# A change to a kernel

A Trainium2 kernel in Tile for eight cores. Each change is traced through the code before it is run; then its result is given, and at the end why.

## The inputs

From the reference program:

~~~python
kernel_name = 'mk_macaron_d1_jaxref_r2_dce682'
~~~

The reference program's inputs, by name, type and shape, before any split over the cores:

~~~text
L0_attn_x: bfloat16 [2, 2048, 2048]
L0_attn_A_log: bfloat16 [2048, 16]
L0_attn_D: bfloat16 [2048]
L0_attn_x_proj_w: bfloat16 [96, 2048]
L0_attn_dt_proj_w: bfloat16 [2048, 64]
L0_attn_dt_proj_b: bfloat16 [2048]
L0_ffn_W_res: bfloat16 [16, 2048]
L0_ffn_W_pre: bfloat16 [4, 2048]
L0_ffn_W_post: bfloat16 [4, 2048]
L0_ffn_H_res_base: bfloat16 [4, 4]
L0_ffn_H_pre_base: bfloat16 [4]
L0_ffn_H_post_base: bfloat16 [4]
L0_ffn_gate: bfloat16 [1]
L0_ffn_W_branch: bfloat16 [512, 512]
~~~

## The kernel

This version passes the check below.

~~~python
from concourse import mybir
import concourse.bass as bass
from concourse.masks import make_identity
from concourse.libnrt import PhysicalAddress
from concourse.replica_groups import logical_to_physical_core_id
from concourse.kernels.custom_comms.operand import get_peer_info
ALU = mybir.AluOpType
AF = mybir.ActivationFunctionType
AX = mybir.AxisListType
bf = mybir.dt.bfloat16
f32 = mybir.dt.float32
GROUPS = [list(range(8))]
NCH = 4
TC = 512
EPS_LN = 1e-5
EPS_RMS = 1.1920929e-07
def input_shard_spec():
    q = ("core_b", "hbm")
    return {
        "L0_attn_A_log": (q, None),
        "L0_attn_D": (q,),
        "L0_attn_dt_proj_w": (q, None),
        "L0_attn_dt_proj_b": (q,),
    }
def kernel(tc, ins, outs):
    nc = tc.nc
    out = outs[0]
    x = ins["L0_attn_x"]
    pid = nc.sync.partition_id()
    from contextlib import ExitStack
    with ExitStack() as st:
        cst = st.enter_context(tc.sbuf_pool(name="cst", bufs=1))
        P1 = st.enter_context(tc.sbuf_pool(name="p1", bufs=1))
        P2 = st.enter_context(tc.sbuf_pool(name="p2", bufs=2))
        SM = st.enter_context(tc.sbuf_pool(name="sm", bufs=6))
        AT = st.enter_context(ExitStack())
        PA = AT.enter_context(tc.sbuf_pool(name="pa", bufs=1))
        PA2 = AT.enter_context(tc.sbuf_pool(name="pa2", bufs=2))
        PB = st.enter_context(tc.psum_pool(name="pb", bufs=2))
        PY = st.enter_context(tc.psum_pool(name="py", bufs=1))
        PM = st.enter_context(tc.psum_pool(name="pm", bufs=2))
        nc.scalar.preload_act_table_set("natural_log_exp_and_others")
        X = [P1.tile([128, 2048], bf, name=f"x{c}") for c in range(NCH)]
        def load_x(c):
            for b in range(2):
                nc.sync.dma_start(out=X[c][b * 64:(b + 1) * 64, :], in_=x[b, bass.ds(pid * 64 + c * TC, 64), :])
        load_x(0)
        idt = cst.tile([128, 128], bf, name="idt")
        make_identity(nc, idt[:])
        eps_ln = cst.tile([128, 1], f32, name="epsln")
        nc.vector.memset(eps_ln[:], EPS_LN)
        eps_rms = cst.tile([128, 1], f32, name="epsrms")
        nc.vector.memset(eps_rms[:], EPS_RMS)
        gate = cst.tile([128, 1], bf, name="gate")
        nc.sync.dma_start(out=gate[:], in_=ins["L0_ffn_gate"][:].partition_broadcast(128))
        base = cst.tile([128, 24], bf, name="base")
        nc.sync.dma_start(out=base[:, 0:16], in_=ins["L0_ffn_H_res_base"][:, :].flatten().partition_broadcast(128))
        nc.sync.dma_start(out=base[:, 16:20], in_=ins["L0_ffn_H_pre_base"][:].partition_broadcast(128))
        nc.sync.dma_start(out=base[:, 20:24], in_=ins["L0_ffn_H_post_base"][:].partition_broadcast(128))
        wcat = PA.tile([24, 2048], bf, name="wcat", tag="h", bufs=6)
        nc.sync.dma_start(out=wcat[0:16, :], in_=ins["L0_ffn_W_res"][:, :])
        nc.sync.dma_start(out=wcat[16:20, :], in_=ins["L0_ffn_W_pre"][:, :])
        nc.sync.dma_start(out=wcat[20:24, :], in_=ins["L0_ffn_W_post"][:, :])
        for c in range(1, NCH):
            load_x(c)
        xpw = PA.tile([96, 2048], bf, name="xpw", tag="h", bufs=6)
        nc.sync.dma_start(out=xpw[:], in_=ins["L0_attn_x_proj_w"][:, :])
        wb = cst.tile([128, 4, 512], bf, name="wb")
        nc.sync.dma_start(out=wb[:], in_=ins["L0_ffn_W_branch"][:, :].rearrange("(k p) n -> p k n", p=128))
        dtw = cst.tile([128, 4, 64], bf, name="dtw")
        nc.sync.dma_start(out=dtw[:], in_=ins["L0_attn_dt_proj_w"][:, :].rearrange("(j p) r -> p j r", p=128))
        alog = cst.tile([128, 4, 16], bf, name="alog")
        nc.sync.dma_start(out=alog[:], in_=ins["L0_attn_A_log"][:, :].rearrange("(j p) n -> p j n", p=128))
        dtb_b = cst.tile([128, 4], bf, name="dtb_b")
        nc.sync.dma_start(out=dtb_b[:], in_=ins["L0_attn_dt_proj_b"][:].rearrange("(j p) -> p j", p=128))
        dsk_b = cst.tile([128, 4], bf, name="dsk_b")
        nc.sync.dma_start(out=dsk_b[:], in_=ins["L0_attn_D"][:].rearrange("(j p) -> p j", p=128))
        gh = cst.tile([128, 1], f32, name="gh")
        gp = cst.tile([128, 1], f32, name="gp")
        gm = cst.tile([128, 1], f32, name="gm")
        nc.scalar.activation(gp[:], gate[:], AF.Abs)
        nc.scalar.activation(gp[:], gp[:], AF.Exp, scale=-1.0)
        nc.vector.tensor_scalar(gp[:], gp[:], 1.0, None, ALU.add)
        nc.vector.reciprocal(gp[:], gp[:])
        nc.vector.tensor_scalar(gm[:], gate[:], 0.0, None, ALU.is_ge)
        nc.vector.tensor_scalar(gh[:], gm[:], 1.0, -0.5, ALU.mult, ALU.add)
        nc.vector.tensor_scalar(gp[:], gp[:], -0.5, None, ALU.add)
        nc.vector.tensor_tensor(gh[:], gh[:], gp[:], ALU.mult)
        nc.vector.tensor_scalar(gh[:], gh[:], 0.25, None, ALU.add)
        g1 = cst.tile([128, 1], f32, name="g1")
        nc.vector.tensor_scalar(g1[:], gh[:], -1.0, 0.5, ALU.mult, ALU.add)
        eye = cst.tile([128, 16], f32, name="eye")
        nc.vector.memset(eye[:], 0.0)
        for i in range(4):
            nc.vector.tensor_copy(eye[:, i * 5:i * 5 + 1], g1[:])
        wT = cst.tile([128, 16, 24], bf, name="wT")
        xpT = cst.tile([128, 16, 96], bf, name="xpwT")
        dwT = cst.tile([64, 4, 128], bf, name="dwT")
        for k0 in range(0, 16, 8):
            ps = PM.tile([128, 8, 128], bf, name="pm")
            for k in range(8):
                nc.tensor.transpose(ps[:, k, 0:24], wcat[:, (k0 + k) * 128:(k0 + k + 1) * 128], idt[0:24, 0:24])
            nc.vector.tensor_copy(wT[:, k0:k0 + 8, :], ps[:, :, 0:24])
        diagD = cst.tile([128, 4, 128], bf, name="diagD")
        Aneg = cst.tile([128, 4, 16], f32, name="Aneg")
        def diag(dst, src, n):
            nc.gpsimd.affine_select(dst, src.unsqueeze(2).broadcast_to([128, n, 128]), pattern=[[0, n], [-1, 128]],
                                    compare_op=ALU.is_equal, fill=0.0, base=0, channel_multiplier=1)
        def setup_attn():
            for k0 in range(0, 16, 8):
                ps = PM.tile([128, 8, 128], bf, name="pm")
                for k in range(8):
                    nc.tensor.transpose(ps[:, k, 0:96], xpw[:, (k0 + k) * 128:(k0 + k + 1) * 128], idt[0:96, 0:96])
                nc.scalar.copy(xpT[:, k0:k0 + 8, :], ps[:, :, 0:96])
            ps = PM.tile([128, 8, 128], bf, name="pm")
            for j in range(4):
                nc.tensor.transpose(ps[0:64, j, :], dtw[:, j, :], idt[:])
            nc.scalar.copy(dwT[:], ps[0:64, 0:4, :])
            diag(diagD[:], dsk_b[:], 4)
            nc.scalar.activation(Aneg[:].rearrange("p a b -> p (a b)"), alog[:].rearrange("p a b -> p (a b)"), AF.Exp)
            nc.gpsimd.tensor_scalar(Aneg[:], Aneg[:], -1.0, None, ALU.mult)
        debt = {"act": 0.0, "pool": 0.0, "pe": 0.0}
        class Meter:
            def __init__(self, eng, key, fixed, rate):
                self.eng, self.key, self.fixed, self.rate = eng, key, fixed, rate
            def __getattr__(self, name):
                f = getattr(self.eng, name)
                def call(out, *args, **kw):
                    n = 1
                    for k in out.shape[1:]:
                        n *= k
                    debt[self.key] += self.fixed + self.rate * n
                    return f(out, *args, **kw)
                return call
        S = Meter(nc.scalar, "act", 0.06, 0.00095)
        G = Meter(nc.gpsimd, "pool", 0.1, 0.0021)
        T = Meter(nc.tensor, "pe", 0.0, 0.0005)
        def layernorm(xt, xn, r2, sums=None):
            lv = SM.tile([128, 1], f32, name="lv")
            rs = SM.tile([128, 1], f32, name="rs")
            nm = SM.tile([128, 1], f32, name="nm")
            if sums is None:
                bs = SM.tile([128, 4, 6], f32, name="bs")
                for k in range(4):
                    nc.vector.bn_stats(bs[:, k, :], xt[:, k * 512:(k + 1) * 512])
                    yield
                mv = SM.tile([128, 2], f32, name="mv")
                nc.vector.bn_aggr(mv[:], bs[:].rearrange("p a b -> p (a b)"))
                mean, var = mv[:, 0:1], mv[:, 1:2]
                yield
            else:
                ng = SM.tile([128, 1], f32, name="ng")
                ss = SM.tile([128, 1], f32, name="ss")
                vr = SM.tile([128, 1], f32, name="vr")
                sj = SM.tile([128, 4], f32, name="sj")
                S.activation(sj[:], sums[:], AF.Identity, scale=-1.0 / 2048, accum_out=ng[:])
                yield
                S.activation(xn[:], xt[:], AF.Square, bias=ng[:], accum_out=ss[:])
                yield
                S.activation(vr[:], ss[:], AF.Identity, scale=1.0 / 2048)
                var = vr[:]
            S.activation(lv[:], var, AF.Ln, bias=eps_ln[:])
            S.activation(rs[:], lv[:], AF.Exp, scale=-0.5)
            if r2 is not None:
                w = SM.tile([128, 1], f32, name="w")
                S.activation(w[:], lv[:], AF.Exp, scale=-1.0)
                S.activation(w[:], var, AF.Ln, bias=eps_rms[:], scale=w[:])
                S.activation(r2[:], w[:], AF.Exp, scale=-0.5)
            yield
            if sums is None:
                nc.vector.tensor_scalar(nm[:], mean, rs[:], -1.0, ALU.mult, ALU.mult)
                yield
                nc.vector.tensor_scalar(xn[:, 0:1024], xt[:, 0:1024], mean, rs[:], ALU.subtract, ALU.mult)
                S.activation(xn[:, 1024:2048], xt[:, 1024:2048], AF.Identity, bias=nm[:], scale=rs[:])
            else:
                S.activation(nm[:], ng[:], AF.Identity, scale=rs[:])
                S.activation(xn[:], xt[:], AF.Identity, bias=nm[:], scale=rs[:])
        def transpose_half(xn, h):
            ps = PM.tile([128, 8, 128], bf, name="pm")
            for k in range(8):
                T.transpose(ps[:, k, :], xn[:, (h * 8 + k) * 128:(h * 8 + k + 1) * 128], idt[:])
            return ps
        def ffn_pre(xt, xn, Z, i, mid=False, sums=None):
            r2 = SM.tile([128, 1], f32, name="r2")
            yield from layernorm(xt, xn, r2, sums)
            yield from wait(3)
            xT = PA.tile([128, 16, 128], bf, name="xT")
            for h in range(2):
                ps = transpose_half(xn, h)
                yield
                (S.copy if h or mid else nc.vector.tensor_copy)(xT[:, h * 8:(h + 1) * 8, :], ps[:])
                yield
            lg = PM.tile([128, 24], f32, name="pm")
            for k in range(16):
                T.matmul(lg[:], xT[:, k, :], wT[:, k, :], start=(k == 0), stop=(k == 15))
            yield
            nc.vector.scalar_tensor_tensor(Z[:, i, :], lg[:], r2[:], base[:], ALU.mult, ALU.add)
            yield
        def bc(ap, n):
            return ap.unsqueeze(2).broadcast_to([ap.shape[0], ap.shape[1], n])
        def rowv(t, T):
            return t[:].rearrange("p a (i j) -> p (a i) j", j=4)
        def colv(t, T):
            return t[:].rearrange("p a (i j) -> p a j i", j=4)
        def chain(Z, coefR, coefP, T, tag):
            v = nc.vector
            G = T * 4
            L = P1.tile([128, T, 16], f32, name=f"L{tag}")
            W = P1.tile([128, T, 16], f32, name=f"W{tag}")
            r = P1.tile([128, G], f32, name=f"r{tag}")
            cc = P1.tile([128, G], f32, name=f"c{tag}")
            s = P1.tile([128, G], f32, name=f"s{tag}")
            Sx = P1.tile([128, T, 8], f32, name=f"Sx{tag}")
            sm = P1.tile([128, T * 2], f32, name=f"smx{tag}")
            Sg = Sx[:].rearrange("p a (b n) -> p a b n", n=4)
            smb = sm[:].rearrange("p (a b) -> p a b", b=2)
            smB = smb.unsqueeze(3).broadcast_to([128, T, 2, 4])
            Zs = Z[:, :, 16:24].rearrange("p a (b n) -> p a b n", n=4)
            v.tensor_scalar(L[:], Z[:, :, 0:16], 10.0, None, ALU.mult)
            v.tensor_reduce(smb, Zs, AX.X, ALU.max)
            yield
            v.tensor_reduce(s[:], rowv(L, T), AX.X, ALU.max)
            v.tensor_tensor(Sg, Zs, smB, ALU.subtract)
            yield
            v.tensor_tensor(rowv(L, T), rowv(L, T), bc(s[:], 4), ALU.subtract)
            nc.scalar.activation(Sx[:], Sx[:], AF.Exp)
            yield
            nc.scalar.activation(W[:], L[:], AF.Exp)
            v.tensor_reduce(smb, Sg, AX.X, ALU.add)
            yield
            v.tensor_reduce(s[:], rowv(W, T), AX.X, ALU.add)
            v.reciprocal(sm[:], sm[:])
            yield
            nc.scalar.activation(s[:], s[:], AF.Ln)
            v.tensor_tensor(Sg, Sg, smB, ALU.mult)
            yield
            v.tensor_tensor(rowv(L, T), rowv(L, T), bc(s[:], 4), ALU.subtract)
            v.tensor_scalar(coefP[:, :, 0:4], Sx[:, :, 0:4], 1.0, None, ALU.mult)
            v.tensor_scalar(coefP[:, :, 4:8], Sx[:, :, 4:8], 0.5, None, ALU.mult)
            yield
            s4 = s[:].rearrange("p (a j) -> p a j", j=4)
            cb = cc[:].rearrange("p (a j) -> p a j", j=4)
            rb = r[:].rearrange("p (a j) -> p a j", j=4)
            def bcol(t3):
                return t3.unsqueeze(2).broadcast_to([128, T, 4, 4])
            def brow(t3):
                return t3.unsqueeze(2).broadcast_to([128, T, 4, 4])
            def m4(t):
                return t[:].rearrange("p a (i j) -> p a i j", j=4)
            v.tensor_reduce(s4, colv(L, T), AX.X, ALU.max)
            yield
            v.tensor_tensor(m4(L), m4(L), bcol(s4), ALU.subtract)
            yield
            nc.scalar.activation(W[:], L[:], AF.Exp)
            yield
            v.tensor_reduce(s4, colv(W, T), AX.X, ALU.add)
            yield
            nc.scalar.activation(s[:], s[:], AF.Ln)
            yield
            v.tensor_tensor(m4(L), m4(L), bcol(s4), ALU.subtract)
            yield
            FL = -42.0
            A = P1.tile([128, T, 16], f32, name=f"A{tag}")
            Lc = P1.tile([128, T, 16], f32, name=f"Lc{tag}")
            G = P1.tile([128, T, 16], f32, name=f"G{tag}")
            RR = P1.tile([128, T, 16], f32, name=f"RR{tag}")
            CR = P1.tile([128, T, 16], f32, name=f"CR{tag}")
            CE = P1.tile([128, T, 16], f32, name=f"CE{tag}")
            RE = P1.tile([128, T, 16], f32, name=f"RE{tag}")
            def fl(t):
                return t[:].rearrange("p a k -> p (a k)")
            def swap(t):
                return t[:].rearrange("p a (j i) -> p a i j", i=4)
            v.memset(RR[:], 0.0)
            v.memset(CR[:], 0.0)
            for it in range(49):
                if it == 0 or it == 25:
                    if it:
                        nc.scalar.activation(rb, m4(RE)[:, :, 0, :], AF.Ln)
                        nc.scalar.activation(cb, m4(CE)[:, :, 0, :], AF.Ln)
                        yield
                        v.tensor_tensor(rb, rb, m4(Lc)[:, :, :, 3], ALU.subtract)
                        v.tensor_tensor(cb, cb, m4(A)[:, :, 3, :], ALU.subtract)
                        yield
                        v.tensor_tensor(rowv(L, T), rowv(L, T), bc(r[:], 4), ALU.add)
                        yield
                        v.tensor_tensor(m4(L), m4(L), bcol(cb), ALU.add)
                        yield
                    v.tensor_scalar(Lc[:], L[:], FL, None, ALU.max)
                    yield
                    v.tensor_tensor(m4(A), m4(Lc), m4(Lc)[:, :, :, 3:4].broadcast_to([128, T, 4, 4]), ALU.subtract)
                    yield
                    v.tensor_tensor(m4(G), m4(A), m4(A)[:, :, 3:4, :].broadcast_to([128, T, 4, 4]), ALU.subtract)
                    nc.scalar.activation(m4(CE), m4(A)[:, :, 3:4, :].broadcast_to([128, T, 4, 4]), AF.Exp)
                    yield
                    v.tensor_tensor(m4(RR)[:, :, :, 1:4], m4(G)[:, :, :, 0:3], m4(G)[:, :, :, 1:4], ALU.subtract)
                    v.tensor_tensor(swap(CR)[:, :, 1:4, :], m4(G)[:, :, 0:3, :], m4(G)[:, :, 1:4, :], ALU.subtract)
                    yield
                    nc.scalar.activation(m4(RR)[:, :, :, 1:4], m4(RR)[:, :, :, 1:4], AF.Exp)
                    nc.scalar.activation(m4(CR)[:, :, :, 1:4], m4(CR)[:, :, :, 1:4], AF.Exp)
                    yield
                v.tensor_tensor_scan(fl(W), fl(RR), fl(CE), 0.0, ALU.mult, ALU.add)
                yield
                if T > 1:
                    v.reciprocal(rb, m4(W)[:, :, :, 3])
                    yield
                    v.tensor_copy(m4(RE), bcol(rb))
                else:
                    v.reciprocal(m4(RE), bcol(m4(W)[:, :, :, 3]))
                yield
                v.tensor_tensor_scan(fl(W), fl(CR), fl(RE), 0.0, ALU.mult, ALU.add)
                yield
                if T > 1:
                    v.reciprocal(cb, m4(W)[:, :, :, 3])
                    yield
                    v.tensor_copy(m4(CE), bcol(cb))
                else:
                    v.reciprocal(m4(CE), bcol(m4(W)[:, :, :, 3]))
                yield
            nc.scalar.activation(G[:], G[:], AF.Exp)
            v.tensor_tensor(m4(W), swap(RE), m4(CE), ALU.mult)
            yield
            v.tensor_tensor(W[:], W[:], G[:], ALU.mult)
            yield
            for a in range(T):
                v.scalar_tensor_tensor(coefR[:, a, :], W[:, a, :], gh[:], eye[:], ALU.mult, ALU.add)
            yield
        def together(*gens):
            gens = list(gens)
            while gens:
                for g in list(gens):
                    if next(g, gens) is gens:
                        gens.remove(g)
        def urgent(gen):
            while True:
                with tc.high_priority():
                    if next(gen, gen) is gen:
                        return
                yield
        YBR = {}
        def ffn_branch(k, xn, cp):
            dpre = P1.tile([128, 4, 128], bf, name="dpre")
            diag(dpre[:], cp[:, 0:4], 4)
            dpost = P1.tile([128, 4, 128], bf, name=f"dpost{k[1]}")
            diag(dpost[:], cp[:, 4:8], 4)
            pp = PM.tile([128, 4, 128], f32, name="pm")
            for cb in range(4):
                for n in range(4):
                    nc.tensor.matmul(pp[:, cb, :], xn[:, n * 512 + cb * 128:n * 512 + (cb + 1) * 128], dpre[:, n, :],
                                     start=(n == 0), stop=(n == 3))
            xp = P1.tile([128, 4, 128], bf, name="xpre")
            nc.scalar.copy(xp[:], pp[:])
            py = PM.tile([128, 512], f32, name="pm")
            for cb in range(4):
                nc.tensor.matmul(py[:], xp[:, cb, :], wb[:, cb, :], start=(cb == 0), stop=(cb == 3))
            y = P1.tile([128, 512], bf, name=f"ybr{k[1]}")
            nc.scalar.copy(y[:], py[:])
            YBR[k] = (dpost, y)
        def wait(n):
            for _ in range(n):
                yield
        def ffn_mix(k, xt, xn, cr, xo, sums=None):
            dpost, y = YBR[k]
            dgr = []
            for s in range(4):
                d = P2.tile([128, 4, 128], bf, name="dgr", bufs=4)
                diag(d[:], cr[:, s * 4:s * 4 + 4], 4)
                debt["pool"] += 0.6
                dgr.append(d)
            yield from wait(5)
            for s in range(4):
                po = PM.tile([128, 512], f32, name="pm")
                T.matmul(po[:], idt[:], xt[:, s * 512:(s + 1) * 512], start=True, stop=False)
                T.matmul(po[:], dpost[:, s, :], y[:], start=False, stop=False)
                for j in range(4):
                    T.matmul(po[:], dgr[s][:, j, :], xn[:, j * 512:(j + 1) * 512], start=False, stop=(j == 3))
                yield
                S.activation(xo[:, s * 512:(s + 1) * 512], po[:], AF.Identity,
                                     accum_out=None if sums is None else sums[:, s:s + 1])
                yield
        ASRC = [PA.tile([128, 8, 5, 64], bf, name=f"asrc{i}") for i in range(2)]
        zero = PA.tile([128, 2048], bf, name="zero", tag="h", bufs=6)
        nc.gpsimd.memset(zero[:], 0.0)
        for i in range(2):
            nc.gpsimd.memset(ASRC[i][96:128, :, 4, :], 0.0)
        REC, YSRC, YDST = [None] * NCH, [None] * NCH, [None] * NCH
        def attn_send(c, x1, mid, sums=None):
            xn = XN[c]
            yield from layernorm(x1, xn, None, sums)
            yield from wait(3)
            src = ASRC[c % 2]
            for h in range(2):
                ps = transpose_half(xn, h)
                yield
                for b in range(2):
                    (S.copy if b or mid else nc.vector.tensor_copy)(
                        src[:, b * 4 + h * 2:b * 4 + h * 2 + 2, 0:4, :],
                        ps[:].rearrange("p (q j) (b t) -> p q j b t", j=4, b=2)[:, :, :, b, :])
                yield
            px = PM.tile([96, 2, 64], f32, name="pm")
            for k in range(16):
                q, j = k // 4, k % 4
                T.matmul(px[:], xpT[:, k, :],
                                 src[:].rearrange("p (b q) j t -> p b q j t", b=2)[:, :, q, j, :], start=(k == 0), stop=(k == 15))
            yield
            for b in range(2):
                (S.copy if b or mid else nc.vector.tensor_copy)(
                    src[0:96, b * 4:b * 4 + 4, 4, :], px[:, b, :].unsqueeze(1).broadcast_to([96, 4, 64]))
            yield
            while c >= 2 and (c - 2, 3) not in PYT:
                yield
            rec = PA2.tile([128, 8, 5, 64], bf, name="arec")
            with tc.collective(replica_groups=GROUPS, shared_outs=[rec[:]], sems=1) as cc:
                (sem,) = cc.sems
                inc = cc.remote_dma_broadcast_einops(
                    rec[:].rearrange("p r j t -> p r (j t)"), src[:].rearrange("p r j t -> p r (j t)"),
                    remote_sem=sem, rearrange="R p S f -> S p R f")
                cc.wait_inc(sem, inc, acquire=[rec[:]])
            REC[c] = rec
            yield
        carry = cst.tile([128, 4, 16], bf, name="carry")
        CUR, PREP = {}, [None] * NCH
        GDONE = [0] * NCH
        DG = [nc.dram_tensor(f"dg{g}", [128 * 2049], bf) for g in range(4)]
        for g in range(4):
            nc.sync.dma_start(out=DG[g][0:128 * 2048].rearrange("(a e) -> a e", a=128), in_=zero[:])
            nc.sync.dma_start(out=DG[g][128 * 2048:128 * 2049].rearrange("(a e) -> a e", a=1), in_=zero[0:1, 0:128])
        def refill(c, g, Bt, cd):
            cb = PA.tile([128, 4, TC], bf, name=f"Cb{g}")
            nc.sync.dma_start(out=cb[:].rearrange("p n t -> p (n t)"),
                              in_=cd[4 * g:4 * g + 4, :].flatten().partition_broadcast(128))
            d = PA.tile([128, 4, 4, 128], bf, name=f"dgB{g}")
            if c == 0 and g == 0:
                diag(d[:].rearrange("p a n t -> p (a n) t"), Bt[:, g, :], 16)
            else:
                dg = DG[g]
                with nc.allow_non_contiguous_dma("diagonal"):
                    nc.sync.dma_start(
                        out=dg[:].rearrange("(a e) -> a e", e=2049)[:, 0:2048].rearrange("a (k b) -> a k b", b=128)[:, :, 0:1],
                        in_=Bt[:, g, :].unsqueeze(2))
                nc.sync.dma_start(out=d[:].rearrange("p a n t -> p (a n t)"),
                                  in_=dg[0:128 * 2048].rearrange("(a e) -> a e", a=128))
            cw = None
            if c:
                cw = PA.tile([128, 4, 4], bf, name=f"cw{g}")
                nc.gpsimd.tensor_tensor(cw[:], carry[:, :, g * 4:g * 4 + 4], A0[c][:, :, g * 4:g * 4 + 4], ALU.mult)
            CUR[c, g] = (cb, d, cw)
        def prep(c):
            rec = REC[c]
            cd = nc.dram_tensor(f"cd{c}", [16, TC], bf)
            nc.sync.dma_start(out=cd[:, :].rearrange("n (r t) -> n r t", r=8), in_=rec[80:96, :, 4, :])
            Bt = PA2.tile([128, 4, 16], bf, name="Bt")
            pt = PM.tile([128, 4, 96], bf, name="pm")
            for tb in range(4):
                for u in range(2):
                    nc.tensor.transpose(pt[u * 64:(u + 1) * 64, tb, :], rec[0:96, 2 * tb + u, 4, :], idt[0:96, 0:96])
            yield
            S.copy(Bt[:].rearrange("p g (b n) -> p g b n", n=4), pt[:, :, 64:80].rearrange("p b (g n) -> p g b n", n=4))
            yield
            dts, pds, azs, dtxs, pts = {}, {}, {}, {}, {}
            def dt_mm(j):
                pds[j] = PM.tile([128, TC], f32, name="pm")
                T.matmul(pds[j][:], dwT[:, j, :], rec[0:64, :, 4, :], start=True, stop=True)
            def dt_abs(j):
                azs[j] = PA.tile([128, TC], f32, name="az"), PA.tile([128, TC], f32, name="rz")
                S.activation(azs[j][0][:], pds[j][:], AF.Abs, bias=dtb[:, j:j + 1])
                S.activation(azs[j][1][:], pds[j][:], AF.Relu, bias=dtb[:, j:j + 1])
            def dt_ln(j):
                dt = dts[j] = PA.tile([128, TC], f32, name="dt", bufs=8)
                dtx = dtxs[j] = PA2.tile([128, TC], bf, name="dtx", bufs=4)
                az, rz = azs[j]
                S.activation(az[:], az[:], AF.Exp, scale=-1.0)
                S.activation(az[:], az[:], AF.Ln, bias=1.0)
                v = nc.vector if c == 0 and j == 0 else G
                v.tensor_tensor(dt[:], az[:], rz[:], ALU.add)
                v.tensor_tensor(dtx[:].rearrange("p (r t) -> p r t", r=8), dt[:].rearrange("p (r t) -> p r t", r=8),
                                rec[:, :, j, :], ALU.mult)
            def dtx_tr(j):
                pts[j] = PM.tile([128, 4, 128], bf, name="pm")
                for tb in range(4):
                    T.transpose(pts[j][:, tb, :], dtxs[j][:, tb * 128:(tb + 1) * 128], idt[:])
            def dtx_ev(j):
                dtxT = PA2.tile([128, 4, 128], bf, name="dtxT", bufs=8)
                S.copy(dtxT[:], pts[j][:])
                DT[c, j] = (dts[j], dtxT)
                if c:
                    if j == 0:
                        A0[c] = PA2.tile([128, 4, 16], f32, name="A0")
                    S.activation(A0[c][:, j, :], Aneg[:, j, :], AF.Exp, scale=dts[j][:, 0:1])
            if c == 0:
                refill(c, 0, Bt, cd)
                for j in range(4):
                    for f in (dt_mm, dt_abs, dt_ln, dtx_tr, dtx_ev):
                        f(j)
                        if f is not dt_abs:
                            yield
            else:
                plan = sorted(((3 * j + k, j, f) for j in range(4)
                               for k, f in ((0, dt_mm), (1, dt_abs), (2, dt_ln), (6, dtx_tr), (7, dtx_ev))),
                              key=lambda z: z[:2])
                for _, j, f in plan:
                    f(j)
                    yield
            for g in range(1 if c == 0 else 0, 4):
                while c and GDONE[c - 1] <= g:
                    yield
                refill(c, g, Bt, cd)
                yield
        DT, PYT, PEND, A0 = {}, {}, [], {}
        items = [(c, g, j) for c in range(NCH) for g in range(4) for j in range(4)]
        def flush():
            c, g, j, h = PEND.pop(0)
            if g == 0:
                PYT[c, j] = PY.tile([128, TC], f32, name=f"py{j}")
                nc.tensor.matmul(PYT[c, j][:], diagD[:, j, :], REC[c][:, :, j, :], start=True, stop=False)
            y = PYT[c, j]
            for m in range(4):
                nc.tensor.matmul(y[:], idt[:], h[:, m, :], start=False, stop=(g == 3 and m == 3))
            if g < 3:
                return
            if j == 0:
                YSRC[c] = PA2.tile([128, 8, 4, 64], bf, name="ysrc")
            nc.scalar.copy(YSRC[c][:, :, j, :], y[:].rearrange("p (r t) -> p r t", r=8))
            if j < 3:
                return
            ysrc = YSRC[c]
            ydst = PA.tile([128, 8, 4, 64], bf, name="ydst")
            with tc.collective(replica_groups=GROUPS, shared_outs=[ydst[:]], sems=1) as cc:
                (sem,) = cc.sems
                inc = cc.remote_dma_broadcast_einops(
                    ydst[:].rearrange("p r j t -> p r (j t)"), ysrc[:].rearrange("p r j t -> p r (j t)"),
                    remote_sem=sem, rearrange="R p S f -> S p R f")
                cc.wait_inc(sem, inc, acquire=[ydst[:]])
            YDST[c] = ydst
        def attention(c, pump):
            def need(d, k):
                for _ in range(200):
                    if k in d:
                        return d[k]
                    pump(True)
                assert False, k
            AQ = {}
            def expo(i):
                _, g, j = items[i // 4]
                dt, _ = need(DT, (c, j))
                a = PA.tile([128, TC], f32, name="a", bufs=8)
                nc.scalar.activation(a[:], dt[:], AF.Exp, scale=Aneg[:, j, g * 4 + i % 4:g * 4 + i % 4 + 1])
                AQ[i] = a
            nxt = i0 = c * 64
            for it in range(c * 16, c * 16 + 16):
                _, g, j = items[it]
                Cb, dgB, cw = need(CUR, (c, g))
                _, dtxT = need(DT, (c, j))
                h = PA.tile([128, 4, TC], bf, name="h", bufs=6)
                for m in range(4):
                    n = g * 4 + m
                    ahead = it * 4 + m + (6 if c or it >= 4 else 2)
                    while nxt <= min(ahead, i0 + 63):
                        expo(nxt)
                        nxt += 1
                    a = AQ.pop(it * 4 + m)
                    pb = PB.tile([128, TC], f32, name="pb")
                    for tb in range(4):
                        nc.tensor.matmul(pb[:, tb * 128:(tb + 1) * 128], dtxT[:, tb, :], dgB[:, tb, m, :], start=True,
                                         stop=(tb > 0 or c == 0))
                        if tb == 0 and c:
                            nc.tensor.matmul(pb[:, 0:1], idt[:], cw[:, j, m:m + 1], start=False, stop=True)
                    nc.vector.tensor_tensor_scan(h[:, m, :], a[:], pb[:], 0.0, ALU.mult, ALU.add)
                    pump()
                v = nc.vector if j == 3 and g >= 2 else nc.gpsimd
                if c < NCH - 1:
                    v.tensor_copy(carry[:, j, g * 4:g * 4 + 4], h[:, :, TC - 1])
                v.tensor_tensor(h[:], h[:], Cb[:], ALU.mult)
                PEND.append((c, g, j, h))
                if len(PEND) > 3:
                    flush()
                if j == 3:
                    GDONE[c] = g + 1
        def add_y(c, xt, sums):
            while YDST[c] is None:
                yield
            if c < NCH - 1:
                yield from wait(10)
            v5 = YDST[c][:].rearrange("p (b q) j t -> p b q j t", b=2)
            for q in range(4):
                ps = PM.tile([128, 512], f32, name="pm")
                T.matmul(ps[:], idt[:], xt[:, q * 512:(q + 1) * 512], start=True, stop=False)
                for j in range(4):
                    for b in range(2):
                        T.matmul(ps[b * 64:(b + 1) * 64, j * 128:(j + 1) * 128], v5[:, b, q, j, :], idt[:],
                                         start=False, stop=(j == 3))
                yield
                S.activation(xt[:, q * 512:(q + 1) * 512], ps[:], AF.Identity, accum_out=sums[:, q:q + 1])
                yield
        dtb = cst.tile([128, 4], f32, name="dtb")
        nc.vector.tensor_copy(dtb[:], dtb_b[:])
        def seq(*gens):
            for g in gens:
                yield from g() if callable(g) else g
        def run(gen):
            for _ in gen:
                pass
        XN = [P1.tile([128, 2048], bf, name=f"xn{c}") for c in range(NCH)]
        GRP = [(0, [0]), (1, [1, 2, 3])]
        def chain_tiles(tag, T):
            return (P1.tile([128, T, 24], f32, name=f"Z{tag}"), P1.tile([128, T, 16], f32, name=f"cR{tag}"),
                    P1.tile([128, T, 8], f32, name=f"cP{tag}"))
        ZA, ZB = chain_tiles("a", 1), chain_tiles("b", 3)
        run(urgent(ffn_pre(X[0], XN[0], ZA[0], 0)))
        together(urgent(chain(*ZA, 1, "s1")),
                 seq(*[ffn_pre(X[c], XN[c], ZB[0], c - 1, True) for c in range(1, 4)], chain(*ZB, 3, "s3")))
        setup_attn()
        zi = [(ZA, 0)] + [(ZB, c - 1) for c in range(1, NCH)]
        for c, (z, i) in enumerate(zi):
            ffn_branch((1, c), XN[c], z[2][:, i, :])
        def tok1(c):
            z, i = zi[c]
            sums = SM.tile([128, 4], f32, name="sums") if c else None
            yield from ffn_mix((1, c), X[c], XN[c], z[1][:, i, :], X[c], sums)
            yield from attn_send(c, X[c], c > 0, sums)
        with tc.high_priority():
            run(tok1(0))
        Z2 = [(chain_tiles("c", 2), [0, 1]), (chain_tiles("e", 1), [2]), (chain_tiles("d", 1), [3])]
        z2 = [(z, k.index(c)) for c in range(NCH) for z, k in Z2 if c in k]
        def tok2(c):
            sums = SM.tile([128, 4], f32, name="sums")
            yield from add_y(c, X[c], sums)
            yield from ffn_pre(X[c], XN[c], z2[c][0][0], z2[c][1], c < 3, sums)
        def preps():
            for c in range(NCH):
                while REC[c] is None:
                    yield
                if c:
                    yield from wait(8)
                yield from prep(c)
        streams = [preps(), seq(wait(10), tok1(1), tok1(2), tok1(3), tok2(0), tok2(1), tok2(2))]
        def pump(force=False):
            for k, v in (("act", 0.55), ("pool", 0.2), ("pe", 0.6)):
                debt[k] = max(0.0, debt[k] - v)
            for s in streams:
                if force or (debt["act"] < 0.8 and debt["pool"] < 3.0 and debt["pe"] < 2.0):
                    next(s, None)
        with tc.manual_schedule(engines={mybir.EngineType.PE, mybir.EngineType.Activation, mybir.EngineType.Pool,
                                         mybir.EngineType.DVE}):
            for c in range(NCH):
                attention(c, pump)
        while PEND:
            flush()
        for s in streams:
            run(s)
        together(urgent(seq(tok2(3), chain(*Z2[2][0], 1, "s1"))), chain(*Z2[0][0], 2, "s2"), chain(*Z2[1][0], 1, "s4"))
        AT.close()
        with tc.sbuf_pool(name="po", bufs=1, reuse_waits="tile") as PO:
            og = [PO.tile([128, 8, 2048], bf, name=f"og{c}") for c in range(NCH)]
            with tc.collective(replica_groups=GROUPS, shared_outs=[o[:] for o in og], sems=NCH) as cc:
                for c in range(NCH):
                    z, i = z2[c]
                    ffn_branch((2, c), XN[c], z[2][:, i, :])
                    run(ffn_mix((2, c), X[c], XN[c], z[1][:, i, :], X[c]))
                for c in range(NCH):
                    for arm in tc.SwitchCoreId([mybir.EngineType.Pool]):
                        r = arm.logical % 8
                        root = PhysicalAddress.from_phys(
                            logical_to_physical_core_id(arm.logical - r, arm.node_id_4), node_id=arm.node_id_4)
                        peer = get_peer_info(arm.pa, root)
                        cc.remote_dma(og[c][:, r, :], X[c][:], remote_sem=cc.sems[c], pid=peer.peer_pid,
                                      routing_id=peer.peer_routing_id, dma_engine_mask=peer.peer_dma_mask)
                        if r == 0:
                            srcs = [PhysicalAddress.from_phys(logical_to_physical_core_id(arm.logical + k, arm.node_id_4),
                                                              node_id=arm.node_id_4) for k in range(8)]
                            cc.wait_inc(cc.sems[c], sum(bin(get_peer_info(s, root).peer_dma_mask).count("1") for s in srcs),
                                        acquire=[og[c][:]])
                    with tc.If(pid == 0):
                        for b in range(2):
                            nc.sync.dma_start(
                                out=out[b, c * TC:(c + 1) * TC, :].rearrange("(r t) d -> t r d", r=8),
                                in_=og[c][b * 64:(b + 1) * 64, :, :])
~~~

## The check

Each version is built for the chip and then run in the instruction-level simulator with its race detector on. The run must end, and the outputs must be finite and agree with the reference within bounds. A version can fail by a data race, a semaphore race, a deadlock, NaN or inf, wrong values, a read of memory that it has not written, or a refusal by the build. The simulator fills memory that was never written with NaN and refuses most reads of bytes that still belong to an earlier tile. Tile gives a tile its slot at its first write; tiles of one tag take their slots in the order in which the code first writes them, while other ready work may be reordered; a deadlock over slots is found when the kernel is built.

## Change 1, to the kernel above

~~~diff
--- before.py
+++ after.py
@@ -471,9 +471,8 @@
                 az, rz = azs[j]
                 S.activation(az[:], az[:], AF.Exp, scale=-1.0)
                 S.activation(az[:], az[:], AF.Ln, bias=1.0)
-                v = nc.vector if c == 0 and j == 0 else G
-                v.tensor_tensor(dt[:], az[:], rz[:], ALU.add)
-                v.tensor_tensor(dtx[:].rearrange("p (r t) -> p r t", r=8), dt[:].rearrange("p (r t) -> p r t", r=8),
+                G.tensor_tensor(dt[:], az[:], rz[:], ALU.add)
+                G.tensor_tensor(dtx[:].rearrange("p (r t) -> p r t", r=8), dt[:].rearrange("p (r t) -> p r t", r=8),
                                 rec[:, :, j, :], ALU.mult)
             def dtx_tr(j):
                 pts[j] = PM.tile([128, 4, 128], bf, name="pm")
@@ -489,11 +488,13 @@
                     S.activation(A0[c][:, j, :], Aneg[:, j, :], AF.Exp, scale=dts[j][:, 0:1])
             if c == 0:
                 refill(c, 0, Bt, cd)
-                for j in range(4):
-                    for f in (dt_mm, dt_abs, dt_ln, dtx_tr, dtx_ev):
+                for step in (((dt_mm, 0), (dt_abs, 0), (dt_ln, 0), (dt_mm, 1), (dtx_tr, 0), (dtx_ev, 0)),
+                             ((dt_abs, 1), (dt_ln, 1)), ((dt_mm, 2),), ((dt_abs, 2), (dt_ln, 2)),
+                             ((dtx_tr, 1), (dtx_ev, 1)), ((dt_mm, 3),), ((dt_abs, 3), (dt_ln, 3)), ((dtx_tr, 2), (dtx_ev, 2)),
+                             (), ((dtx_tr, 3), (dtx_ev, 3))):
+                    for f, j in step:
                         f(j)
-                        if f is not dt_abs:
-                            yield
+                    yield
             else:
                 plan = sorted(((3 * j + k, j, f) for j in range(4)
                                for k, f in ((0, dt_mm), (1, dt_abs), (2, dt_ln), (6, dtx_tr), (7, dtx_ev))),
@@ -622,23 +623,36 @@
             run(tok1(0))
         Z2 = [(chain_tiles("c", 2), [0, 1]), (chain_tiles("e", 1), [2]), (chain_tiles("d", 1), [3])]
         z2 = [(z, k.index(c)) for c in range(NCH) for z, k in Z2 if c in k]
+        ZREADY = []
         def tok2(c):
             sums = SM.tile([128, 4], f32, name="sums")
             yield from add_y(c, X[c], sums)
             yield from ffn_pre(X[c], XN[c], z2[c][0][0], z2[c][1], c < 3, sums)
+            if c == 1:
+                ZREADY.append(Z2[0][0][0])
         def preps():
             for c in range(NCH):
                 while REC[c] is None:
                     yield
                 if c:
                     yield from wait(8)
+                    LIM[0] = 2.5
                 yield from prep(c)
-        streams = [preps(), seq(wait(10), tok1(1), tok1(2), tok1(3), tok2(0), tok2(1), tok2(2))]
+        LIM = [9.0, 2.5, 9.0]
+        def lim(i, v):
+            LIM[i] = v
+            return iter(())
+        def chain_when(z, T, tag):
+            while z[0] not in ZREADY:
+                yield
+            yield from chain(*z, T, tag)
+        early = chain_when(Z2[0][0], 2, "s2")
+        streams = [preps(), seq(wait(14), tok1(1), lambda: lim(1, 0.8), tok1(2), tok1(3), tok2(0), tok2(1), tok2(2)), early]
         def pump(force=False):
             for k, v in (("act", 0.55), ("pool", 0.2), ("pe", 0.6)):
                 debt[k] = max(0.0, debt[k] - v)
-            for s in streams:
-                if force or (debt["act"] < 0.8 and debt["pool"] < 3.0 and debt["pe"] < 2.0):
+            for s, m in zip(streams, LIM):
+                if force and s is not early or debt["act"] < m and debt["pool"] < 2 * m + 2 and debt["pe"] < 4.0:
                     next(s, None)
         with tc.manual_schedule(engines={mybir.EngineType.PE, mybir.EngineType.Activation, mybir.EngineType.Pool,
                                          mybir.EngineType.DVE}):
@@ -646,9 +660,9 @@
                 attention(c, pump)
         while PEND:
             flush()
-        for s in streams:
+        for s in streams[:2]:
             run(s)
-        together(urgent(seq(tok2(3), chain(*Z2[2][0], 1, "s1"))), chain(*Z2[0][0], 2, "s2"), chain(*Z2[1][0], 1, "s4"))
+        together(urgent(seq(tok2(3), chain(*Z2[2][0], 1, "s1"))), early, chain(*Z2[1][0], 1, "s4"))
         AT.close()
         with tc.sbuf_pool(name="po", bufs=1, reuse_waits="tile") as PO:
             og = [PO.tile([128, 8, 2048], bf, name=f"og{c}") for c in range(NCH)]
~~~

### Trace

1. The diff, in order.
 - `dt_ln`: both adds and products now go to `G` for every (c, j). Tiles `dt`, `dtx`, `az`, `rz`, `rec`; debt key "pool".
 - `prep(0)`: a ten-entry step table replaces the plain loop. Tag `pm` (2 PSUM slots), `az`/`rz` (1 slot each).
 - `tok2`: appends Z of group "c" to `ZREADY` after c == 1.
 - `preps`/`LIM`/`lim`: per-stream limits; `wait(10)` becomes `wait(14)`.
 - `early`: chain "s2" becomes a third stream, pumped inside `manual_schedule`.
 - `pump`: new gate `debt["act"] < m and debt["pool"] < 2 * m + 2 and debt["pe"] < 4.0`.
 - Tail: `streams[:2]` are run, and `early` joins `together`.

2. `G.tensor_tensor(dt[:], az[:], rz[:], ALU.add)`: all operands are SBUF tiles, and `rec` is SBUF. The Trainium skill bars GpSimd from PSUM, and `pds` is read by `S.activation` alone. `G` inside `prep` is the Meter; the `G` of `chain` is local there. Legal.

3. Does the new c = 0 order lose a `pm` slot? First entry: pds0 takes A, `dt_abs(0)` frees it, pds1 takes B, pts0 takes A, `dtx_ev(0)` frees it. Entry 1 frees B. Later entries hold at most one tile over a yield. Stream 1 is still in `wait(14)`, because stream 0 has the looser limit (9 against 2.5) and finishes these entries on its twelfth step. The `az`/`rz` order also holds: every `dt_abs(j)` and its `dt_ln(j)` share an entry, before the next `dt_abs`.

4. Does every name precede its read? `dtx_tr(j)` follows `dt_ln(j)` for j = 0..3, and `DT[0, 0]` is set in the entry that follows `refill`. `LIM` is bound before any generator starts. `lambda: lim(1, 0.8)` is called by `seq` and returns an empty iterator. `z[0] not in ZREADY` compares the same object by identity. These work.

5. Can `early` read Z too soon, or be finished twice? `tok2(0)` precedes `tok2(1)` in one `seq`, and the append follows `ffn_pre`, so both Z rows are written. If the generator is exhausted, `together` removes it at once. Its "s2" tiles in P1 are those that the old tail call made. If `tok2(1)` is late, `run(streams[1])` completes it before `together`.

6. The gates move code in a fixed engine order, so the single-slot tags matter. `ydst = PA.tile(...)` has one slot. YDST[0] is read by `add_y(0)`, which stream 1 reaches only after `tok1(3)`. ydst of c = 1 is first written in `flush` of item 31, at the end of it = 34. Unlike `arec`, guarded by `while c >= 2 and (c - 2, 3) not in PYT`, nothing here waits for `add_y(0)`. Question: how late is `add_y(0)` emitted now?

7. Debt at the start of attention: the metered setup leaves act about 17.3, pool 2.4, pe 13. `prep(0)` adds act 11 and pool 4 × 2.35 = 9.4 (each Pool op costs 0.1 + 0.0021 × 512 = 1.175). About 13 forced pumps pass by it = 4. Act falls below 2.5 near natural pump 34, so `tok1(1)` starts near 36. Its 26 steps end near 61, which sets REC[1].

8. At it = 16, `need(CUR, (1, 0))` forces about 28 pumps: the remaining waits, two prep steps, 20 plan steps and a refill. Stream 1 moves with them: `tok1(2)` completes, and `tok1(3)` reaches about step 5. Pool debt is then about 2.0 + 9.4 + 2.4 − 5.6, near 8. REC[2] is set, and the limits are `LIM[0]` = 2.5 (pool below 7) and `LIM[1]` = 0.8 (pool below 3.6).

9. Middle trip, counting pumps from it = 16. Stream 0 resumes near pump 11, when act falls below 2.5: three refills, eight waits, then prep(2). The first `dt_ln` comes near pump 26 at pool about 3, lifting it to a little over 5, so stream 1's gate is open for only a step or two before that. The others follow near 29, 34 and 46, since stream 0 needs only pool below 7. Total to decay for stream 1: 8 + 9.4 − 3.6 = 13.8, at 0.2 a pump, or 69 pumps. Stream 1 makes almost no steps until then.

10. From pump 69, `tok1(3)` has about 21 steps and some act stalls, ending near 96. `add_y(0)` then has `wait(10)` and eight steps, so its last matmul is near pump 113, or it = 44. No `need` forces stream 1 in between: CUR[2, 0] is filled by it = 32.

11. What happens on the queues? If the ydst collective is issued from Pool, as the closing code's `SwitchCoreId([Pool])` suggests, Pool stops at it = 34 until the readers of YDST[0] finish. Item 35's product `v.tensor_tensor(h[:], h[:], Cb[:], ALU.mult)` is (2, 0, 3), so it is on Pool behind the collective. PE's `flush` of item 35 comes at the end of it = 38, about pump 92. PE would stop there, before the `add_y(0)` matmuls of it = 44. Pool then needs PE and PE needs Pool.

12. Checking the estimate against the old gate: there both streams shared act 0.8 and pool 3.0, so stream 1 stepped whenever stream 0 did. The same count puts its last `add_y(0)` matmul near pump 90 to 95, at the edge of 92. The hand count is therefore uncertain by several pumps, but the change delays stream 1 by about 20. The lowering of the ydst collective, including which queue holds its ready signal, is not printed.

13. Other slots: prep(2) cannot overrun `dt` (8) or `dtxT` (8), because prep(1) finishes only with GDONE[0] = 4. The `arec` guard is intact. `pm` with three holders likely only stalls PE until Act, or DVE for `lg`, evacuates: those instructions do not depend on the stalled matmul, but they must also not stand, in their engine's order, behind work that waits for PE.

14. Weighing: operands, names, the `pm` order at c = 0 and the early chain close by printed lines. The one open fault is the single `ydst` slot, where stream 0's looser pool limit starves stream 1 past the point at which PE needs Pool. It rests on an approximate count and on the collective sitting in Pool's order. The forecast is a slot deadlock found at build, with a pass as the strong alternative.

Verdict before the run: it deadlocks (chance of passing: 45 in 100).

### Result

The version deadlocked.

~~~text
concourse.bass_interp.DeadlockException: Deadlock detected!
Tile ydst_3418 (needed by I-3419, InstRemoteDMABroadcastHostgenTriggerAnt from kernel.py::529) is waiting for a slot of tag 'ydst' (without tag= or offset=, a tile's tag is its name) of pool 'pa' (bufs=1); all of that tag's slots are held by ydst_2553.
Tile a_3683 (needed by I-3684, InstActivation from kernel.py::548) is waiting for a slot of tag 'a' (without tag= or offset=, a tile's tag is its name) of pool 'pa' (bufs=8); all of that tag's slots are held by a_3547, a_3556, a_3583, a_3594, a_3612, a_3623, a_3658, a_3669.
If the tiles on a line above must be live at the same time, raise bufs= for their tag or give some of them another tag.
Core 0, ins I-3420, InstRegisterAlu from kernel.py::529 deadlocked waiting for instruction I-3419, InstRemoteDMABroadcastHostgenTriggerAnt from kernel.py::529 to start in instruction I-3420
Core 0, ins I-3421, InstRemoteDMABroadcastHostgenTriggerAnt from kernel.py::531 deadlocked waiting for instruction I-3419, InstRemoteDMABroadcastHostgenTriggerAnt from kernel.py::529 to complete in instruction I-3421
Core 0, ins I-3421, InstRemoteDMABroadcastHostgenTriggerAnt from kernel.py::531 deadlocked waiting for instruction I-3420, InstRegisterAlu from kernel.py::529 to start in instruction I-3421
Core 0, ins I-3422, InstRemoteWaitInc from kernel.py::534 deadlocked waiting for instruction I-3419, InstRemoteDMABroadcastHostgenTriggerAnt from kernel.py::529 to complete in instruction I-3422
Core 0, ins I-3422, InstRemoteWaitInc from kernel.py::534 deadlocked waiting for instruction I-3421, InstRemoteDMABroadcastHostgenTriggerAnt from kernel.py::531 to complete in instruction I-3422
Core 0, ins I-3470, InstTensorCopy from kernel.py::573 deadlocked waiting for instruction I-3422, InstRemoteWaitInc from kernel.py::534 to start in instruction I-3470
[cut]
~~~

## Trying a fix

Steps 10 and 11 found it: `ydst_3418` of c = 1 waits for `ydst_2553`, whose `add_y(0)` readers are emitted later; the I-3419 trigger blocks I-3470 behind it. The repair must emit `add_y(c - 1)` first, as `arec` is guarded, pumping both streams. The message is cut.

~~~diff
--- before.py
+++ after.py
@@ -509,4 +509,5 @@
                 yield
         DT, PYT, PEND, A0 = {}, {}, [], {}
+        YREAD = set()
         items = [(c, g, j) for c in range(NCH) for g in range(4) for j in range(4)]
         def flush():
@@ -526,4 +527,6 @@
                 return
             ysrc = YSRC[c]
+            while c and c - 1 not in YREAD:
+                pump(True)
             ydst = PA.tile([128, 8, 4, 64], bf, name="ydst")
             with tc.collective(replica_groups=GROUPS, shared_outs=[ydst[:]], sems=1) as cc:
@@ -594,4 +597,5 @@
                 S.activation(xt[:, q * 512:(q + 1) * 512], ps[:], AF.Identity, accum_out=sums[:, q:q + 1])
                 yield
+            YREAD.add(c)
         dtb = cst.tile([128, 4], f32, name="dtb")
         nc.vector.tensor_copy(dtb[:], dtb_b[:])
~~~

Every reader of the old `ydst` is now emitted before the next trigger, so Pool waits only for earlier work. The loop ends: `YDST[c - 1]` and `PYT[c, 3]` exist by then. Both streams move together, so a `pm` tile held by `prep` is evacuated first. No space is added. The risk is the burst of forced steps, which may expose another order fault on `pm` or in the early chain. Chance of passing: 82 in 100.

The patched version passed the check.

The run confirms that emitting `add_y(c - 1)` before the next `ydst` trigger closes the deadlock, and no second fault on `pm` or in the early chain showed; the patched version was not run on a chip. The patch cures the fault for the check. It gives up debt pacing in the forced steps. The try's sentence on `pm` is too strong: `prep` can hold both `pm` slots over a yield, as with `dtx_tr(0)` followed by `dt_mm(2)`, and a third tile then waits for an evacuation that is emitted after it. For c = 3 the guard acts after the manual schedule, where its need was not tested alone.

## Why change 1 failed

In a manual schedule, a tile of a tag whose slots are all held can be written only if, in each engine's order, no reader of the tile that must free its slot stands behind work that the blocked write holds up. The rule comes from the slot lines of the message and the fixed engine order. `cc.wait_inc` itself would hold no engine in a run. Before the change only the pacing kept `add_y(0)` early enough; no line forced it.

On a chip. The build stops while the instructions are being ordered, so no program exists and nothing reaches a chip.

The trace in hindsight. The forecast was right. Step 6 found the unguarded slot, and steps 8 to 11 decided it. One sentence of step 12 is false: under the old gate stream 1 did not step "whenever stream 0 did", because `pump` tests the debts again for each stream, after stream 0's step has added its own. The verdict did not rest on it.

Step 11's assumption that the collective stands in Pool's order, left open in step 12, is borne out for the build's order: the `carry` copy waits for the collective's wait to start. Its claim about PE rests on code order, since the message is cut. Steps 7 to 10 and 12 are estimates, and step 12's margin for the passing kernel is a guess. The trace named no second fault, and the patched version showed none.

To carry over. When a change alters how interleaved generators are paced inside a manual schedule, check for every tag whose slots run out that no reader of the old tile stands, in its engine's order, behind work that waits for the next write. Emitting the last use of the old tile before that write, for every such tag, is enough, but more than is needed. Where no guard forces either, the pacing arithmetic alone decides it.
